# A change to a kernel

A Trainium2 kernel in raw Bass. Each change is traced through the code before it is run; then its result is given, and at the end why.

## The inputs

From the reference program:

~~~python
kernel_name = 'mk_gnn_preln_d2_gnn_r8_9b3e1d'
~~~

The reference program's inputs, by name, type and shape:

~~~text
x: float32 [6250, 64]
src: int32 [206250]
dst: int32 [206250]
edge_attr_64: float32 [206250, 64]
edge_weight: float32 [206250]
node_vec: float32 [6250]
node_vec1: float32 [6250, 1]
node_vec1_n2: float32 [6250, 1]
L0_gnn_gate_w1: float32 [4, 64, 128]
L0_gnn_gate_w2: float32 [4, 1, 64]
L0_gnn_msg_w1: float32 [4, 128, 128]
L0_gnn_msg_w2: float32 [4, 64, 128]
L1_gnn_prob_w: float32 [1, 64]
L1_gnn_review_score_w: float32 [1, 64]
L1_gnn_review_w: float32 [64, 64]
~~~

## The kernel

This version passes the check below. Parts that the changes do not touch are left out, as marked.

~~~python
import concourse.bass as bass
import numpy as np
from concourse import mybir
from contextlib import ExitStack
F32, F32R, I32 = mybir.dt.float32, mybir.dt.float32r, mybir.dt.int32
ALU = mybir.AluOpType
ACT = mybir.ActivationFunctionType
AX = mybir.AxisListType
P = 128
N = 6250
D = 64
E = 206250
H = 4
NT = -(-N // P)
NP = NT * P
# ... lines 16 to 28 left out
CH = 7
NCH = NT // CH
SLOPE = 0.2
EPS = 1e-5
ZW = ROWS * W0 // P // 5
HID = NK * P
WT = HID + 2
# ... lines 36 to 39 left out
RUN_BITS = 11
# ... lines 41 to 45 left out
assert P * RUN >= EP and RUN == 4 * B and NP <= 1 << FIELD
assert COPIES == 2 and NT % CH == 0 and NB >= 12 and NBW > NB - 4 and ROWS * W0 % (P * 5) == 0
def gnn(nc, x, src, dst, src_rows, dst_rows, dst_all, edge_attr, edge_weight, node_vec, node_vec1, node_vec1_n2,
        w1, gate_w2, msg_w2, prob_w, score_w, review_w, out):
    ctx = ExitStack()
    with ctx:
# ... lines 52 to 70 left out
        parts = [sb(f"parts{j}", [P, T, CH, W0]) for j in range(2)]
        first_squares = parts[0][:, :, :, :].rearrange("p a t w -> p (a t w)")[:, 0:NT * D].rearrange("p (t d) -> p t d", d=D)
        zeros = parts[1][:, :, :, :].rearrange("p a t w -> p (a t w)")[:, 0:ZW]
        x_sb = sb("x_sb", [P, NT, D])
        centered = sb("centered", [P, NT, D])
        table_sb = sb("table_sb", [P, NT, D + 1])
        stat = sb("stat", [P, 4, NT])
        pos_sb = sb("pos_sb", [P, NT])
        cj_sb = sb("cj_sb", [P, NT])
        ci_sb = sb("ci_sb", [P, NT])
        node_sb = sb("node_sb", [P, NT])
        ident = sb("ident", [P, P])
        spare = sb("spare", [P, 1])
        before = sb("before", [P, P])
# ... lines 85 to 102 left out
        w1_near = sb("w1_near", [P, HID])
# ... lines 104 to 106 left out
        h_parts = [parts[0][:, :, :, :].rearrange("p a t w -> p (a t w)")[:, 4 * WT:4 * WT + NT * D]
                   .rearrange("p (t d) -> p t d", d=D), table_sb[:, :, 0:D]]
        low_row = [parts[0][:, :, :, :].rearrange("p a t w -> p (a t w)")[:, 2 * j * WT:2 * (j + 1) * WT] for j in range(2)]
        tails = sb("tails", [P, NT, 2, 2])
# ... lines 111 to 126 left out
        near_parts = [window[j][:, 0:HID] for j in range(2)]
# ... lines 128 to 140 left out
        terms_quad = [terms0[0][:, :, :], terms0[1][:, :, :],
                      parts_flat[0][:, 4 * WT + NT * D:4 * WT + NT * D + T * W0].rearrange("p (t w) -> p t w", w=W0),
# ... lines 143 to 158 left out
        feat_at = 2 * CH * W0
# ... lines 160 to 176 left out
        inverse = sb("inverse", [P, CH, H])
        empty = sb("empty", [P, CH])
        shift = sb("shift", [P, NT])
        squares = work[:, 0:NT * D].rearrange("p (t d) -> p t d", d=D)
        mean = beta_scaled[:, 0:CH * D].rearrange("p (t d) -> p t d", d=D)
        feat_T = beta[0:D, :, :, :].rearrange("p t h d -> p (t h d)")[:, 0:CH * P].rearrange("d (t p) -> d t p", p=P)
# ... lines 183 to 201 left out
        sqrt_in = sem("sqrt_in")
        sqrt_out = sem("sqrt_out")
# ... lines 204 to 260 left out
        tail_step = sem("tail_step")
# ... lines 262 to 264 left out
        parts_split = sem("parts_split")
# ... lines 266 to 268 left out
        near_high_ready = sem("near_high_ready")
        near_low_ready = sem("near_low_ready")
        less_ready = sem("less_ready")
        x_in = sem("x_in")
# ... lines 273 to 275 left out
        tail_ready = sem("tail_ready")
# ... lines 277 to 380 left out
        LAYER0_STEPS = [0]
# ... lines 382 to 404 left out
        def _(sp):
            sp.dma_start(x_sb[:, :, :], nodes(x)).then_inc(x_in, 16)
# ... lines 407 to 411 left out
            sp.dma_start(dots_w[:, 0, :], prob_w.broadcast_to([P, D])).then_inc(loaded, 16)
            sp.dma_start(dots_w[:, 1, :], score_w.broadcast_to([P, D])).then_inc(loaded, 16)
            sp.dma_start(review_w_sb[:, :], review_w).then_inc(loaded, 16)
            for a in range(2):
                sp.dma_start(w1_near[a * D:(a + 1) * D, :], w1[0:D, :]).then_inc(loaded, 16)
# ... lines 417 to 427 left out
            def load0(b, half, j):
# ... lines 429 to 435 left out
                sp.dma_start(key_rows[j][:, :, :],
                             src_rows[bass.ds(b, 1)].broadcast_to([P, T, P])).then_inc(edge_in[j], 16)
            def load_index(b, a):
                sp.dma_start(src_pairs[a][:, :], by_src_dst[:, bass.ds(b * T, 2 * T)]).then_inc(index_in[a], 16)
            def load0_windows(b, quad, m):
# ... lines 441 to 450 left out
                sp.dma_start(dst_rows_sb[j][D:P, :, :],
                             by_src[bass.ds(b, 1)].broadcast_to([P - D, T, P])).then_inc(window_in[j], 16)
# ... lines 453 to 460 left out
            for t in range(NT):
# ... lines 462 to 478 left out
            with sp.If(fit):
                sp.wait_ge(lists_stored, 48)
                sp.wait_ge(pads_out, 16)
                sp.wait_ge(row_out[0], 16 * ((NT + 1) // 2))
                sp.wait_ge(row_out[1], 16 * (NT // 2))
                sp.wait_ge(high_out[0], 32 * ((NT + 1) // 2))
                sp.wait_ge(high_out[1], 32 * (NT // 2))
# ... lines 486 to 490 left out
            def read_sums0(c, copies):
                if c >= 2 and copies == 1:
                    sp.wait_ge(part_free, c - 1)
                elif c >= 2:
                    sp.wait_ge(x_summed, 2 * (c - 1))
                for t in range(copies):
                    sp.dma_start(parts[c % 2][:, t, :, :],
                                 nodes(sums0[t][0:NP, :])[:, c * CH:(c + 1) * CH, :]).then_inc(part_in[c % 2], 16)
# ... lines 499 to 506 left out
            with sp.If(fit):
# ... lines 508 to 511 left out
                for c in range(NCH):
                    read_sums0(c, 1)
            with sp.Else():
                for k in range(COPIES):
                    sp.wait_ge(scattered[k], added(NB))
                for c in range(NCH):
                    read_sums0(c, COPIES)
            for c in range(NCH):
                sp.wait_ge(table_ready, c + 1)
                sp.dma_start(nodes(src_table)[:, c * CH:(c + 1) * CH, :],
                             table_sb[:, c * CH:(c + 1) * CH, :]).then_inc(src_tabled, 16)
            def load1(b, half, j):
# ... lines 524 to 536 left out
                sp.dma_start(key_rows[j][:, :, :],
                             dst_rows[bass.ds(b, 1)].broadcast_to([P, T, P])).then_inc(edge_in1[j], 16)
# ... lines 539 to 554 left out
            def read_sums1(copies):
                for c in range(NCH):
                    if c == 0:
                        sp.wait_ge(sums1_landed, 1)
                    if c < 2:
                        sp.wait_ge(part_free, NCH)
                    else:
                        sp.wait_ge(part_free, NCH + c - 1)
                    for t in range(copies):
                        sp.dma_start(parts[c % 2][:, t, :, 0:W1],
                                     nodes(sums1[t][0:NP, :])[:, c * CH:(c + 1) * CH, :]).then_inc(part_in1[c % 2], 16)
            with sp.If(fit):
                sp.wait_ge(x_summed, 2 * NCH)
                sp.dma_start(nodes(x1_table), x_sb[:, :, :]).then_inc(x1_stored, 16)
                sp.dma_start(nodes(out), x_sb[:, :, :]).then_inc(out_set, 16)
# ... lines 570 to 573 left out
            with sp.Else():
                blocks(sp, load1)
                read_sums1(T)
                sp.wait_ge(chunk_out, NCH)
                sp.dma_start(nodes(out), x_sb[:, :, :]).then_inc(stored, 16)
                sp.wait_ge(stored, 16)
        @block.gpsimd
        def _(pool):
# ... lines 582 to 587 left out
            nc.gpsimd.tensor_copy(before[:, :], spare[:, 0:1].broadcast_to([P, P])).then_inc(made, 1)
# ... lines 589 to 591 left out
            nc.gpsimd.iota(node_sb[:, :], pattern=[[1, NT]], base=0, channel_multiplier=NT,
# ... lines 593 to 596 left out
            def gather0(b, half, j):
# ... lines 598 to 602 left out
                for t in range(T):
                    pool.indirect_dma_start(
                        out=ends[j][:, t, 0:D], out_offset=None, in_=row_table,
                        in_offset=bass.IndirectOffsetOnAxis(ap=src_sb[j][:, t:t + 1], axis=0)).then_inc(gathered[j], 16)
                    pool.indirect_dma_start(
                        out=ends[j][:, t, D:2 * D + 1], out_offset=None, in_=col_table,
                        in_offset=bass.IndirectOffsetOnAxis(ap=dst_sb[j][:, t:t + 1], axis=0)).then_inc(gathered[j], 16)
            def scatter_tile(b, j, t):
# ... lines 611 to 615 left out
                pool.indirect_dma_start(
                    out=sums0[k], out_offset=bass.IndirectOffsetOnAxis(ap=target[j][:, t:t + 1], axis=0),
                    in_=summed0[t][:, :], in_offset=None, compute_op=ALU.add).then_inc(scattered[k], 16)
# ... lines 619 to 635 left out
            def gather0_tiles(m, begin):
                for t in range(begin, begin + T // 2):
                    pool.indirect_dma_start(
                        out=ends[m][:, t, :], out_offset=None, in_=split_table,
                        in_offset=bass.IndirectOffsetOnAxis(ap=src_pairs[m // 2][:, m % 2 * T + t:m % 2 * T + t + 1],
                                                            axis=0)).then_inc(gathered0[m], 16)
            def add_rows(quad, m):
# ... lines 643 to 649 left out
                pool.dma_start(sums0[0][bass.ds(first, WIN0), :], quad_sum[m * WIN0:(m + 1) * WIN0, :],
                               accum_op=ALU.add).then_inc(quad_added, 16)
            def edges0_windows(b, quad, m):
                more = not (isinstance(b, int) and b >= NBW - 3)
                adds = m >= 2 and not first_four(b)
                if more:
                    gather0_windows(b + 3, quad + (m + 3) // 4, (m + 3) % 4)
                if adds:
                    add_rows(quad - 1, 2 * m - 4)
                if more:
                    gather0_tiles((m + 3) % 4, T // 2)
# ... lines 661 to 666 stand in the diff
                nc.gpsimd.tensor_copy(low_row[t % 2].rearrange("p (a w) -> p a w", a=2)[:, :, 0:2],
                                      tails[:, t, :, :]).then_inc(tail_ready, 1)
            fit = fits(pool)
            with pool.If(fit):
                pool.wait_ge(tables_split, 32)
                for b in range(3):
                    gather0_windows(b, 0, b)
                    gather0_tiles(b, T // 2)
                pool.wait_ge(zeroed, 16 * 5)
                fours(pool, edges0_windows)
                for m in range(2 * LAST_M - 2, 4):
# ... lines 678 to 689 left out
            with pool.If(fit):
                for c in range(NCH):
                    pool.wait_ge(part_in[c % 2], 16 * (c // 2 + 1))
                    pool.sem_inc(part_sum, 1)
            with pool.Else():
                for c in range(NCH):
                    pool.wait_ge(part_in[c % 2], 16 * COPIES * (c // 2 + 1))
                    nc.gpsimd.tensor_tensor(parts[c % 2][:, 0, :, :], parts[c % 2][:, 0, :, :],
                                            parts[c % 2][:, 1, :, :], ALU.add).then_inc(part_sum, 1)
            def gather1(b, half, j):
# ... lines 700 to 703 left out
                for t in range(T):
                    pool.indirect_dma_start(
                        out=ends1[j][:, t, :], out_offset=None, in_=src_table,
                        in_offset=bass.IndirectOffsetOnAxis(ap=src_sb[j][:, t:t + 1], axis=0)).then_inc(gathered1[j], 16)
            def scatter1(b, half, j):
                pool.wait_ge(dup_step1, 4 * b + 4)
                pool.wait_ge(summed1_ready, b + 1)
                for t in range(T):
                    wait(pool, scattered1[t], 16 * b)
                    settle(pool)
                    pool.indirect_dma_start(
                        out=sums1[t], out_offset=bass.IndirectOffsetOnAxis(ap=target[j][:, t:t + 1], axis=0),
                        in_=summed1[j][:, t, :], in_offset=None, compute_op=ALU.add).then_inc(scattered1[t], 16)
# ... lines 717 to 720 left out
            def gather1_windows(b, quad, half, m, odd):
# ... lines 722 to 726 left out
                for t in range(T):
                    pool.indirect_dma_start(
                        out=ends1_windows[m][:, t, :], out_offset=None, in_=src_table,
                        in_offset=bass.IndirectOffsetOnAxis(ap=src_quads[odd][:, m, t:t + 1], axis=0)).then_inc(gathered1w[m], 16)
            def edges1_windows(b, quad, half, m, odd):
                gather1_windows(b, quad, half, m, odd)
            pool.wait_ge(src_tabled, 16 * NCH)
            with pool.If(fit):
                quads(pool, edges1_windows)
            with pool.Else():
# ... lines 737 to 742 left out
                for c in range(NCH):
                    pool.wait_ge(part_in1[c % 2], 64 * (c // 2 + 1))
                    nc.gpsimd.tensor_tensor(parts[c % 2][:, 2, :, 0:W1], parts[c % 2][:, 2, :, 0:W1],
                                            parts[c % 2][:, 3, :, 0:W1], ALU.add).then_inc(part_sum1, 1)
        @block.scalar
        def _(act):
            def zero_sums1(t):
                act.dma_start(sums1[t].rearrange("(p a) w -> p a w", p=P),
                              zeros[:, 0:W1].unsqueeze(1).broadcast_to([P, ROWS // P, W1])).then_inc(zeroed1, 16)
            def zero_sums0(c, done):
# ... lines 753 to 760 stand in the diff
                nc.scalar.activation(scaled[k % NL][:, :], ps_hidden[k % NL][:, :], ACT.Copy,
                                     scale=SLOPE).then_inc(scaled_ready, 1)
            def scale_beta(b, half):
                act.wait_ge(second_done, NK * b + NK)
                wait(act, beta_ready, 2 * (b - 1) + half + 1)
                nc.scalar.activation(beta_scaled[:, half * B:(half + 1) * B], ps_beta[half][:, :], ACT.Copy,
                                     scale=SLOPE).then_inc(beta_scaled_ready, 1)
            def copy_sum(b, t):
                act.wait_ge(summed, 4 * b + t + 1)
                wait(act, scattered[t % COPIES], added(b - 1) + 16 * (t // COPIES + 1))
                nc.scalar.activation(summed0[t][:, :], ps_sum[:, 0:W0], ACT.Copy).then_inc(summed_ready, 1)
            def edges0(b, half, j):
# ... lines 773 to 783 left out
                nc.scalar.activation(alpha_scaled[:, :], ps_alpha[:, 0:T * H], ACT.Copy,
                                     scale=SLOPE).then_inc(alpha_scaled_ready, 1)
# ... lines 786 to 803 left out
            def scale_pair(b, a):
                act.wait_ge(pair_done, 2 * b + a + 1)
                wait(act, beta_ready, 2 * (b - 1) + a + 1)
                nc.scalar.activation(beta_scaled[:, a * B:(a + 1) * B], ps_beta[a][:, :], ACT.Copy,
                                     scale=SLOPE).then_inc(beta_scaled_ready, 1)
# ... lines 809 to 816 left out
            def scale_alpha(b):
                act.wait_ge(gates_turned, b + 1)
                wait(act, alpha_ready, b)
                nc.scalar.activation(alpha_scaled[:, :].rearrange("p (t c r) -> p t c r", c=2, r=2), alpha_turned, ACT.Copy,
                                     scale=SLOPE).then_inc(alpha_scaled_ready, 1)
# ... lines 822 to 855 left out
                        act.wait_ge(high_out[t % 2], 32 * (t // 2))
                    nc.scalar.activation(high_row[t % 2][k], project_bank(t, k)[:, 0:n], ACT.Copy).then_inc(high_ready, 1)
            def copy_low(t):
                for k, n in enumerate((B, HID - B)):
                    act.wait_ge(high_taken, 2 * t + k + 1)
                    if t >= 2:
                        act.wait_ge(row_out[t % 2], 16 * (t // 2))
                    nc.scalar.activation(low_row[t % 2][:, 2 + k * B:2 + k * B + n].bitcast(F32R), project_bank(t, k)[:, 0:n],
                                         ACT.Copy).then_inc(low_ready, 1)
            act.wait_ge(loaded, 16 * LOADS)
            nc.scalar.activation(near_parts[0], w1_near[:, :], ACT.Copy).then_inc(near_high_ready, 1)
# ... lines 867 to 882 stand in the diff
            act.wait_ge(zeros_set, 1)
            zero_sums0(0, zeroed)
            for n, (k, inward, of, _) in enumerate(TURNS[:-1]):
                for i in range(2):
                    act.wait_ge(sort_turned, 4 * n + i + 1)
                    if inward or k == SORT_BITS:
                        nc.scalar.activation(runs[1 - of][:, i * B:(i + 1) * B], turn_banks[i][:, :],
                                             ACT.Copy).then_inc(sort_moved, 1)
                    else:
                        nc.scalar.activation(runs[1 - of][:, i * B:(i + 1) * B], turn_banks[i][:, :],
                                             ACT.Copy, scale=signs[:, k - RUN_BITS:k - RUN_BITS + 1]).then_inc(sort_moved, 1)
            fit = fits(act)
            with act.If(fit):
                act.wait_ge(high_out[0], 32 * ((NT + 1) // 2))
                act.wait_ge(high_out[1], 32 * (NT // 2))
# ... lines 898 to 917 left out
            def root_chunk(c):
                act.wait_ge(var_ready, c + 1)
                nc.scalar.activation(stat[:, 2, c * CH:(c + 1) * CH], stat[:, 1, c * CH:(c + 1) * CH], ACT.Sqrt).then_inc(rooted, 1)
            def norm_chunk(c):
                act.wait_ge(shift_ready, c + 1)
                for t in range(c * CH, (c + 1) * CH):
                    nc.scalar.activation(centered[:, t, :], x_sb[:, t, :], ACT.Relu, bias=shift[:, t:t + 1],
                                         scale=stat[:, 3, t:t + 1]).then_inc(normed, 1)
            def square_chunk(c):
                act.wait_ge(x_summed, 2 * c + 2)
                for t in range(c * CH, (c + 1) * CH):
                    nc.scalar.activation(squares[:, t, :], x_sb[:, t, :], ACT.Square, bias=stat[:, 0, t:t + 1], scale=-float(D),
                                         accum_out=stat[:, 1, t:t + 1]).then_inc(squared, 1)
            for c in range(NCH + 1):
# ... lines 932 to 934 left out
                if c < NCH:
# ... lines 936 to 990 left out
            with act.Else():
                blocks(act, edges1)
                copy_sum1(NB - 1, 1)
                for c in range(NCH):
# ... lines 995 to 997 left out
                                         ACT.Copy).then_inc(feat_T_ready, 1)
                    nc.scalar.activation(feat_T[:, 4:CH, :].rearrange("d t p -> d (t p)"), ps_hidden[1][0:D, 0:(CH - 4) * P],
                                         ACT.Copy).then_inc(feat_T_ready, 1)
        @block.vector
        def _(dve):
            def link(ins):
                LAYER0_STEPS[0] += 1
                ins.then_inc(step, 1)
                dve.wait_ge(step, LAYER0_STEPS[0])
            nc.vector.memset(zeros, 0.0).then_inc(zeros_set, 1)
# ... lines 1008 to 1036 stand in the diff
                nc.vector.tensor_tensor(equal[j][:, :, :], key_rows[j][:, :, :],
                                        keys[j][:, :].unsqueeze(2).broadcast_to([P, T, P]),
                                        ALU.is_equal).then_inc(here, 1)
                dve.wait_ge(here, 4 * b + 1)
                nc.vector.tensor_tensor(earlier[:, :, :], equal[j][:, :, :].bitcast(F32),
                                        before[:, :].unsqueeze(1).broadcast_to([P, T, P]), ALU.mult).then_inc(here, 1)
                dve.wait_ge(here, 4 * b + 2)
                nc.vector.tensor_reduce(out=earlier_max[:, :], in_=earlier[:, :, :], axis=AX.X,
                                        op=ALU.max).then_inc(here, 1)
                dve.wait_ge(here, 4 * b + 3)
                before_target()
# ... lines 1048 to 1064 left out
            def weigh_beta(b, j):
                dve.wait_ge(beta_ready, 2 * b + 2)
                dve.wait_ge(weight_ready, b + 1)
                nc.vector.tensor_tensor(
                    terms0[j][:, :, 0:H * D].rearrange("p t (h d) -> p t h d", h=H), beta[:, :, :, :],
                    terms0[j][:, :, H * D:H * D + H].unsqueeze(3).broadcast_to([P, T, H, D]),
                    ALU.mult).then_inc(terms_ready, 1)
# ... lines 1072 to 1084 left out
            def edges0(b, half, j):
# ... lines 1086 to 1106 left out
                nc.vector.tensor_tensor(terms0[j][:, :, H * D:H * D + H], alpha_exp[:, :, :],
                                        ends[j][:, :, 2 * D:2 * D + 1].broadcast_to([P, T, H]),
                                        ALU.mult).then_inc(weight_ready, 1)
# ... lines 1110 to 1131 left out
            def spread_weights(b, quad, m):
# ... lines 1133 to 1135 left out
                nc.vector.tensor_tensor(terms_quad[m][:, :, H * D:H * D + H], alpha_exp[:, :, :],
                                        ends[m][:, :, 2 * D:2 * D + 1].broadcast_to([P, T, H]),
                                        ALU.mult).then_inc(weight_ready, 1)
            def weigh_pair(b, a, m):
                dve.wait_ge(beta_turned, 2 * b + a + 1)
                dve.wait_ge(weight_ready, b + 1)
                nc.vector.tensor_tensor(
                    terms_quad[m][:, :, a * 2 * D:(a + 1) * 2 * D].rearrange("p t (h d) -> p t h d", d=D),
                    ps_beta[a][:, :].rearrange("p (t h d) -> p t h d", t=T, d=D),
                    terms_quad[m][:, :, H * D + 2 * a:H * D + 2 * a + 2].unsqueeze(3).broadcast_to([P, T, 2, D]),
                    ALU.mult).then_inc(terms_ready, 1)
            def match_src(b, quad, m):
                if m == 0:
                    wait(dve, summed, quad)
                nc.vector.tensor_tensor(hot_quad[m], columns[:, 0:WIN0].unsqueeze(1).broadcast_to([P, T, WIN0]),
                                        src_offset[:, bass.ds(b * T, T)].unsqueeze(2).broadcast_to([P, T, WIN0]),
# ... lines 1152 to 1182 left out
            nc.vector.tensor_scalar(first_dst[:, :], dst_all_sb.rearrange("p (w e) -> p w e", e=T)[0:1, :, 0], float(NP - WIN), None,
# ... lines 1184 to 1187 left out
            nc.vector.tensor_copy(tails[:, :, :, 0], node_sb[:, :].unsqueeze(2).broadcast_to([P, NT, 2])).then_inc(tail_step, 1)
# ... lines 1189 to 1193 left out
            nc.vector.tensor_scalar(signs[:, 0:7], lane[:, 0:7], -2.0, 1.0, ALU.mult, ALU.add).then_inc(signs_step, 1)
# ... lines 1195 to 1203 left out
            nc.vector.tensor_scalar(runs[0], runs[1], signs[:, 0:1], None, ALU.mult).then_inc(sort_step, 1)
# ... lines 1205 to 1207 left out
            at = 0
# ... lines 1209 to 1216 left out
            def order_pairs(out, of, turned):
                for o, op in zip(out, (ALU.min, ALU.max)):
                    sorted_by[0] += 1
                    if turned:
                        nc.vector.scalar_tensor_tensor(out=o, in0=of[1], scalar=-1.0, in1=of[0], op0=ALU.mult,
# ... lines 1222 to 1232 left out
            def offsets_of_targets():
                dve.wait_ge(firsts_spread, 1)
                nc.vector.tensor_tensor(offset[:, :].rearrange("p (w e) -> p w e", e=4 * T), dst_fours,
                                        ps_sum[:, 0:NB].rearrange("p (w a) -> p w a", a=4)[:, :, 0:1]
                                        .broadcast_to([P, NB // 4, 4 * T]), ALU.subtract).then_inc(fits_step, 1)
            def steps_of_quads():
# ... lines 1239 to 1242 left out
                nc.vector.tensor_tensor(carry_at[:, 1:NQ], quad_firsts[:, 1:NQ], carry_from[:, :], ALU.subtract).then_inc(carry_step, 1)
            def furthest_offset():
                dve.wait_ge(fits_step, 3)
                nc.vector.tensor_reduce(out=reach[:, 1:2], in_=offset[:, :], axis=AX.X, op=ALU.max).then_inc(fits_step, 1)
            def nearest_offset():
                nc.vector.tensor_reduce(out=reach[:, 2:3], in_=offset[:, :], axis=AX.X, op=ALU.min).then_inc(fits_step, 1)
            def reach_of_quads():
                dve.wait_ge(carry_step, 3)
                nc.vector.tensor_reduce(out=reach[:, 7:8], in_=carry_at[:, :], axis=AX.X, op=ALU.min).then_inc(carry_step, 1)
# ... lines 1252 to 1254 left out
                nc.vector.tensor_tensor(carry_at[:, :], spare[:, 0:1].broadcast_to([P, NQ]), carry_at[:, :], ALU.subtract).then_inc(carry_step, 1)
                dve.wait_ge(carry_step, 6)
                nc.vector.tensor_scalar(carry_at[:, :], carry_at[:, :], float(NP), None, ALU.subtract).then_inc(carry_step, 1)
            def split_far_weights():
                dve.wait_ge(w_high_ready, 1)
                for j in range(2):
                    nc.vector.tensor_tensor(window[j][0:D, 0:HID], w1_far[0:D, :], w1_high[0:D, :].bitcast(F32),
                                            ALU.subtract).then_inc(w_low_ready, 1)
            def turn_runs(n, k, inward, of):
                assert TURNS[n] == (k, inward, of, sorted_by[0])
                if n == 1:
                    split_far_weights()
                elif n == 2:
                    offsets_of_targets()
                elif n == 3:
                    steps_of_quads()
                elif n == 4:
                    furthest_offset()
                elif n == 5:
                    nearest_offset()
                elif n == 6:
                    reach_of_quads()
                for i in range(2, 4):
                    dve.wait_ge(sort_turned, 4 * n + i + 1)
                    sorted_by[0] += 1
                    if inward or k == SORT_BITS:
                        nc.vector.tensor_copy(runs[1 - of][:, i * B:(i + 1) * B], turn_banks[i][:, :]).then_inc(sort_step, 1)
                    else:
                        nc.vector.tensor_scalar(runs[1 - of][:, i * B:(i + 1) * B], turn_banks[i][:, :],
# ... lines 1284 to 1292 stand in the diff
                    run = (1 << (k - RUN_BITS)) if inward and k < SORT_BITS else None
                    at = sort_pass(at, 1 << i, run, turned=inward and i == k - RUN_BITS - 1)
            assert at == 0 and TURNS[-1][2:] == (at, sorted_by[0])
            dve.wait_ge(sort_step, sorted_by[0])
            nc.vector.tensor_scalar(runs[1].bitcast(I32), runs[0].bitcast(I32), FIELD, FIELD_MASK,
                                    ALU.logical_shift_right, ALU.bitwise_and).then_inc(src_listed, 1)
            dve.wait_ge(src_listed, 1)
            src_blocks = runs[1].bitcast(I32).rearrange("q (a e) -> q a e", e=B)
            nc.vector.tensor_reduce(out=block_ends[:, 0, :], in_=src_blocks, axis=AX.X, op=ALU.min).then_inc(ends_step, 1)
            nc.vector.tensor_reduce(out=block_ends[:, 1, :], in_=src_blocks, axis=AX.X, op=ALU.max).then_inc(ends_step, 1)
            dve.wait_ge(ends_step, 1)
            nc.vector.tensor_copy(block_first[:, :], block_ends[:, 0, :]).then_inc(firsts_listed, 1)
            for a in range(4):
                nc.vector.tensor_scalar(beta_scaled[:, a * P:(a + 1) * P], ident[:, :], block_ends[:, 0, a:a + 1], None,
                                        ALU.mult).then_inc(spread_in, 1)
            nc.vector.memset(beta_scaled[:, 4 * P:5 * P], 1.0).then_inc(spread_in, 1)
            dve.wait_ge(ends_step, 2)
            nc.vector.tensor_tensor(reach[:, 3:7], block_ends[:, 1, :], block_ends[:, 0, :], ALU.subtract).then_inc(ends_step, 1)
            dve.wait_ge(ends_step, 3)
            dve.wait_ge(fits_step, 5)
            nc.vector.tensor_scalar(reach[:, 3:7], reach[:, 3:7], float(WIN - WIN0), None, ALU.add).then_inc(ends_step, 1)
            nc.vector.tensor_scalar(reach[:, 2:3], reach[:, 2:3], -1.0, float(WIN - 1), ALU.mult, ALU.add).then_inc(ends_step, 1)
            dve.wait_ge(ends_step, 5)
            nc.vector.tensor_reduce(out=reach[:, 0:1], in_=reach[:, 1:7], axis=AX.X, op=ALU.max).then_inc(reach_ready, 1)
            def field_of(bank, shift):
                tiles = bank[:, :].bitcast(I32).rearrange("p (c q) -> p q c", q=P)[:, 0:NQ, :]
                return (tiles, shift, FIELD_MASK, ALU.logical_shift_right, ALU.bitwise_and)
# ... lines 1320 to 1332 left out
            for i in range(4):
                nc.vector.tensor_tensor(src_offset[:, :].rearrange("p (q c) -> p q c", c=4 * T)[:, :, 4 * i:4 * i + 4],
                                        src_lists[:, :, 4 * i:4 * i + 4],
                                        ps_sum[:, i * P:i * P + NQ].unsqueeze(2).broadcast_to([P, NQ, T]),
                                        ALU.subtract).then_inc(field_step, 1)
            dve.wait_ge(reach_turned, 1)
            dve.wait_ge(field_step, 8)
            nc.vector.tensor_reduce(out=reach[0:1, 7:8], in_=ps_alpha[0:1, 0:P], axis=AX.X,
                                    op=ALU.max).then_inc(fits_step, 1)
            dve.wait_ge(fits_step, 6)
            nc.vector.tensor_scalar(fits_sb[:, :], reach[0:1, 7:8], float(WIN - 1), None,
# ... lines 1344 to 1355 left out
            with dve.Else():
                dve.wait_ge(tables_split, 32)
                nc.vector.tensor_copy(table_sb[:, :, 0:D], centered[:, :, :]).then_inc(tables_back, 1)
# ... lines 1359 to 1363 left out
            def variance(c):
                dve.wait_ge(squared, CH * (c + 1))
                nc.vector.tensor_scalar(stat[:, 1, c * CH:(c + 1) * CH], stat[:, 1, c * CH:(c + 1) * CH], 1.0 / D ** 3, EPS,
                                        ALU.mult, ALU.add).then_inc(var_ready, 1)
            def weigh_chunk(c):
                q = parts[c % 2]
                dve.wait_ge(part_sum, c + 1)
                link(nc.vector.scalar_tensor_tensor(out=inverse[:, :, :], in0=q[:, 0, :, W0 - 1:W0].broadcast_to([P, CH, H]),
                                                   scalar=0.0, in1=q[:, 0, :, H * D:H * D + H], op0=ALU.is_equal, op1=ALU.add))
                link(nc.vector.reciprocal(inverse[:, :, :], inverse[:, :, :]))
                link(nc.vector.tensor_scalar(inverse[:, :, :], inverse[:, :, :], 1e-16, 1.0 / H, ALU.add, ALU.mult))
                nc.vector.tensor_tensor(q[:, 1, :, 0:H * D].rearrange("p t (h d) -> p t h d", h=H),
                                        q[:, 0, :, 0:H * D].rearrange("p t (h d) -> p t h d", h=H),
                                        inverse[:, :, :].unsqueeze(3).broadcast_to([P, CH, H, D]), ALU.mult).then_inc(part_free, 1)
            def shift_chunk(c):
                at = slice(c * CH, (c + 1) * CH)
                dve.wait_ge(rooted, c + 1)
                link(nc.vector.reciprocal(stat[:, 3, at], stat[:, 2, at]))
                nc.vector.scalar_tensor_tensor(out=shift[:, at], in0=stat[:, 0, at], scalar=-1.0 / D, in1=stat[:, 3, at],
                                               op0=ALU.mult, op1=ALU.mult).then_inc(shift_ready, 1)
            def add_pairs(c):
                q = parts[c % 2]
                dve.wait_ge(part_free, c + 1)
                link(nc.vector.tensor_tensor(q[:, 1, :, 0:2 * D], q[:, 1, :, 0:2 * D], q[:, 1, :, 2 * D:4 * D], ALU.add))
            def add_chunk(c):
                q = parts[c % 2]
                x_chunk = x_sb[:, c * CH:(c + 1) * CH, :]
                link(nc.vector.tensor_tensor(q[:, 1, :, 0:D], q[:, 1, :, 0:D], q[:, 1, :, D:2 * D], ALU.add))
                nc.vector.tensor_tensor(x_chunk, x_chunk, q[:, 1, :, 0:D], ALU.add).then_inc(x_summed, 1)
            def sum_chunk(c):
                x_chunk = x_sb[:, c * CH:(c + 1) * CH, :]
                dve.wait_ge(x_summed, 2 * c + 1)
                nc.vector.tensor_reduce(out=stat[:, 0, c * CH:(c + 1) * CH], in_=x_chunk, axis=AX.X, op=ALU.add).then_inc(x_summed, 1)
            def table_chunk(c):
                dve.wait_ge(normed, CH * (c + 1))
                nc.vector.tensor_tensor(table_sb[:, c * CH:(c + 1) * CH, 0:D], centered[:, c * CH:(c + 1) * CH, :],
                                        cj_sb[:, c * CH:(c + 1) * CH].unsqueeze(2).broadcast_to([P, CH, D]),
                                        ALU.mult).then_inc(table_ready, 1)
            link(nc.vector.tensor_copy(table_sb[:, :, D:D + 1], cj_sb[:, :].unsqueeze(2)))
            for c in range(NCH + 2):
                if c < NCH:
                    weigh_chunk(c)
                    add_pairs(c)
                if 1 <= c <= NCH:
                    variance(c - 1)
                if c < NCH:
                    add_chunk(c)
                if 1 <= c <= NCH:
                    shift_chunk(c - 1)
                if c < NCH:
# ... lines 1414 to 1416 left out
            def edges1(b, half, j):
                def before_equal():
# ... lines 1419 to 1421 left out
                    elif b < 2:
# ... lines 1423 to 1431 left out
                for a in range(2):
                    nc.vector.tensor_tensor(products[:, a, :, :], feat[j][:, :, :],
                                            dots_w[:, a, :].unsqueeze(1).broadcast_to([P, T, D]),
                                            ALU.mult).then_inc(dot_step, 1)
                wait(dve, gates_ready, b)
                for a in range(2):
                    dve.wait_ge(dot_step, 4 * b + 1 + a)
                    nc.vector.tensor_reduce(out=dots[:, a, :], in_=products[:, a, :, :], axis=AX.X,
                                            op=ALU.add).then_inc(dot_step, 1)
                find_targets(b, j, dst_sb, dup_step1, before_equal, before_target)
                dve.wait_ge(gates_ready, b + 1)
                nc.vector.tensor_tensor(feat_gate[:, :], gates[:, 1, :], attn[j][:, :], ALU.mult).then_inc(terms1_step, 1)
# ... lines 1444 to 1446 left out
                nc.vector.tensor_tensor(terms1[j][:, :, 0:D], ends1[j][:, :, 0:D],
                                        gates[:, 0, :].unsqueeze(2).broadcast_to([P, T, D]), ALU.mult).then_inc(terms1_step, 1)
                dve.wait_ge(terms1_step, 4 * b + 2)
                nc.vector.tensor_tensor(feat_gate[:, :].unsqueeze(2), feat_gate[:, :].unsqueeze(2),
                                        ends1[j][:, :, D:D + 1], ALU.mult).then_inc(terms1_step, 1)
                dve.wait_ge(terms1_step, 4 * b + 3)
                nc.vector.tensor_tensor(terms1[j][:, :, D:W1], feat[j][:, :, :],
                                        feat_gate[:, :].unsqueeze(2).broadcast_to([P, T, D]), ALU.mult).then_inc(terms1_step, 1)
            def edge_gates(b, half, m, odd):
# ... lines 1456 to 1460 left out
                for a in range(2):
                    nc.vector.tensor_tensor(products[:, a, :, :], feat_quads[odd][:, m, :, :],
                                            dots_w_ps[:, a, :].unsqueeze(1).broadcast_to([P, T, D]),
                                            ALU.mult).then_inc(dot_step, 1)
                wait(dve, gates_ready, b)
                for a in range(2):
                    dve.wait_ge(dot_step, 4 * b + 1 + a)
                    nc.vector.tensor_reduce(out=dots[:, a, :], in_=products[:, a, :, :], axis=AX.X,
                                            op=ALU.add).then_inc(dot_step, 1)
            def finish_rows(quad, half, odd):
# ... lines 1471 to 1474 left out
                nc.vector.scalar_tensor_tensor(out=out_rows[odd], in0=sum_projected, scalar=ci_windows[odd][:, 0:1],
                                               in1=x_windows[odd], op0=ALU.mult, op1=ALU.add).then_inc(out_ready, 1)
# ... lines 1477 to 1480 left out
            def edges1_windows(b, quad, half, m, odd):
# ... lines 1482 to 1488 left out
                nc.vector.tensor_tensor(hot_four[m], columns_ps.unsqueeze(1).broadcast_to([P, T, WIN]),
                                        offset[:, bass.ds(b * T, T)].unsqueeze(2).broadcast_to([P, T, WIN]),
                                        ALU.is_equal).then_inc(hot_ready, 1)
                dve.wait_ge(gates_ready, b + 1)
                nc.vector.tensor_tensor(feat_gate_ps, gates_ps[:, 1, :], attn_quads[odd][:, m, :], ALU.mult).then_inc(terms1_step, 1)
                dve.wait_ge(gathered1w[m], 64 * (quad + 1))
                nc.vector.tensor_tensor(terms1_windows[m][:, :, 0:D], ends1_windows[m][:, :, 0:D],
                                        gates_ps[:, 0, :].unsqueeze(2).broadcast_to([P, T, D]), ALU.mult).then_inc(terms1_step, 1)
                dve.wait_ge(terms1_step, 4 * b + 2)
                nc.vector.tensor_tensor(feat_gate_ps.unsqueeze(2), feat_gate_ps.unsqueeze(2),
                                        ends1_windows[m][:, :, D:D + 1], ALU.mult).then_inc(terms1_step, 1)
                dve.wait_ge(terms1_step, 4 * b + 3)
                nc.vector.tensor_tensor(terms1_windows[m][:, :, D:W1], feat_quads[odd][:, m, :, :],
                                        feat_gate_ps.unsqueeze(2).broadcast_to([P, T, D]), ALU.mult).then_inc(terms1_step, 1)
            def add_copies(c):
                q = parts[c % 2]
                dve.wait_ge(part_in1[c % 2], 64 * (c // 2 + 1))
                nc.vector.tensor_tensor(q[:, 0, :, 0:W1], q[:, 0, :, 0:W1], q[:, 1, :, 0:W1], ALU.add).then_inc(copies_added, 1)
                dve.wait_ge(part_sum1, c + 1)
                dve.wait_ge(copies_added, 2 * c + 1)
                nc.vector.tensor_tensor(q[:, 0, :, 0:W1], q[:, 0, :, 0:W1], q[:, 2, :, 0:W1], ALU.add).then_inc(copies_added, 1)
                dve.wait_ge(copies_added, 2 * c + 2)
            def finish_chunk(c):
# ... lines 1512 to 1514 left out
                nc.vector.tensor_tensor(mean[:, :, :], q[:, 0, :, 0:D],
                                        ps_sum[:, 0:CH * D].rearrange("p (t d) -> p t d", t=CH), ALU.add).then_inc(mean_step, 1)
                dve.wait_ge(mean_step, c + 1)
                nc.vector.tensor_tensor(mean[:, :, :], mean[:, :, :],
                                        ci_sb[:, c * CH:(c + 1) * CH].unsqueeze(2).broadcast_to([P, CH, D]),
                                        ALU.mult).then_inc(part_free, 1)
                dve.wait_ge(part_free, NCH + c + 1)
                nc.vector.tensor_tensor(x_sb[:, c * CH:(c + 1) * CH, :], x_sb[:, c * CH:(c + 1) * CH, :],
                                        mean[:, :, :], ALU.add).then_inc(chunk_out, 1)
# ... lines 1524 to 1528 left out
            with dve.Else():
                blocks(dve, edges1)
                for c in range(NCH):
                    finish_chunk(c)
        @block.tensor
        def _(pe):
# ... lines 1535 to 1564 left out
            def second_product(b, k):
# ... lines 1566 to 1570 left out
                for t in range(T):
                    if k < 2:
                        o, w = ps_alpha[:, t * H + 2 * k:t * H + 2 * k + 2], gate_w2_sb[:, k, 0:2]
                    else:
                        at = (t % 2) * H * D + (k - 2) * D
                        o, w = ps_beta[t // 2][:, at:at + D], msg_w2_sb[:, k - 2, :]
# ... lines 1577 to 1585 left out
            def gate_product(b):
                pe.wait_ge(hidden_ready, NK * b + 2)
                wait(pe, gates_copied, b)
                for f in range(2):
                    for c in range(2):
                        at = (2 * f + c) * WIN0
                        last = nc.tensor.matmul(ps_alpha[at:at + WIN0, 0:2 * P], gate_w2_sb[:, c, :],
# ... lines 1593 to 1664 left out
                if not is_last(b):
                    transpose_ends(b + 1, half + j, 1 - j)
                second_product(b, 4)
                if begun:
                    sum_tile(b - 1, 3, 1 - j)
                second_product(b, 5)
            pe.wait_ge(made, 7)
            pe.wait_ge(loaded, 16 * LOADS)
            pe.wait_ge(fits_step, 1)
            pe.wait_ge(firsts_ready, 1)
            nc.tensor.matmul(ps_sum[:, 0:NB], ones[:, :], first_dst[:, :], start=True,
# ... lines 1676 to 1681 stand in the diff
                last.then_inc(h_turned, 1)
            def project(t):
                pe.wait_ge(h_T_ready, t + 1)
                for k, n in enumerate((B, HID - B)):
                    wait(pe, low_ready, 2 * (t - 2) + k + 1)
                    o = project_bank(t, k)[:, 0:n]
                    nc.tensor.matmul(o, h_T[t % 2][:, :], near_parts[0][:, k * B:k * B + n], start=True, stop=False)
                    nc.tensor.matmul(o, h_T[t % 2][:, :], near_parts[1][:, k * B:k * B + n], start=False,
                                     stop=True).then_inc(projected, 1)
            def project_rest(t):
                for k, n in enumerate((B, HID - B)):
                    pe.wait_ge(high_ready, 2 * t + k + 1)
                    o = project_bank(t, k)[:, 0:n]
                    nc.tensor.matmul(o, h_T[t % 2][:, :], near_parts[0][:, k * B:k * B + n], start=True, stop=False)
# ... lines 1696 to 1702 stand in the diff
            pe.wait_ge(less_ready, 1)
            project(0)
            for t in range(NT):
                if t + 1 < NT:
                    project(t + 1)
                project_rest(t)
                if t + 2 < NT:
                    turn_column(t + 2)
            pe.wait_ge(low_ready, 2 * NT)
            def turn_run(of, steps):
                pe.wait_ge(sort_step, steps)
# ... lines 1714 to 1781 left out
            def project_sums(c):
                pe.wait_ge(copies_added, 2 * c + 2)
                wait(pe, feat_T_ready, 2 * c)
                for t in range(CH):
# ... lines 1786 to 1788 left out
                pe.wait_ge(feat_T_ready, 2 * c + 2)
                wait(pe, mean_step, c)
                for t in range(CH):
                    last = nc.tensor.matmul(ps_sum[:, t * D:(t + 1) * D], feat_T[:, t, :], review_w_sb[:, :],
                                            start=True, stop=True)
                last.then_inc(review_done, 1)
            with pe.If(fit):
                quads(pe, edges1_windows)
                turn_window(NQ - 1)
                project_window(NQ - 1)
            with pe.Else():
# ... lines 1800 to 1806 stand in the diff
    import concourse.bacc as bacc
    from concourse.bass_utils import run_bass_kernel_spmd
    def padded(a, n, value=0):
        a = np.asarray(a)
        return np.concatenate([a, np.full((n - a.shape[0],) + a.shape[1:], value, a.dtype)])
    src, dst = padded(src, EP, N), padded(dst, EP, N)
    first = np.concatenate([np.asarray(L0_gnn_gate_w1).reshape(2 * P, P), np.asarray(L0_gnn_msg_w1).reshape(4 * P, P)])
    arrays = {
        "x": padded(x, NP),
        "src": src.reshape(NB, P, T), "dst": dst.reshape(NB, P, T),
        "src_rows": src.reshape(NB, P, T).transpose(0, 2, 1), "dst_rows": dst.reshape(NB, P, T).transpose(0, 2, 1),
# ... lines 1818 to 1820 left out
        "node_vec": padded(node_vec, NP, 1).reshape(P, NT),
        "node_vec1": padded(node_vec1, NP).reshape(P, NT),
        "node_vec1_n2": padded(node_vec1_n2, NP).reshape(P, NT),
# ... lines 1824 to 1836 left out
~~~

## The check

Each version is built for the chip and then run in the instruction-level simulator with its race detector on. The run must end, and the outputs must be finite and agree with the reference within bounds. A version can fail by a data race, a semaphore race, a deadlock, NaN or inf, wrong values, a read of memory that it has not written, or a refusal by the build. The simulator fills memory that was never written with NaN and refuses most reads of bytes that still belong to an earlier tile.

## Change 1, to the kernel above

~~~diff
--- before.py
+++ after.py
@@ -661,6 +661,7 @@
                 if adds:
                     add_rows(quad - 1, 2 * m - 3)
             pool.wait_ge(tail_step, 2)
+            pool.wait_ge(sqrt_out, NT)
             for t in range(NT):
                 if t >= 2:
                     pool.wait_ge(row_out[t % 2], 16 * (t // 2))
@@ -753,8 +754,17 @@
                 flat = sums0[c].rearrange("(p a) w -> p (a w)", p=P)
                 for k in range(5):
                     act.dma_start(flat[:, k * ZW:(k + 1) * ZW], zeros).then_inc(done, 16)
+            act.wait_ge(x_in, 16)
             act.wait_ge(sqrt_in, 1)
+            for t in range(NT):
+                nc.scalar.activation(first_squares[:, t, :], x_sb[:, t, :], ACT.Square, bias=stat[:, 0, t:t + 1],
+                                     scale=-float(D), accum_out=stat[:, 1, t:t + 1]).then_inc(sqrt_out, 1)
+            act.wait_ge(sqrt_in, 2)
             nc.scalar.activation(stat[:, 2, :], stat[:, 1, :], ACT.Sqrt).then_inc(sqrt_out, 1)
+            def first_norm(c):
+                for t in range(c * CH, (c + 1) * CH):
+                    nc.scalar.activation(centered[:, t, :], x_sb[:, t, :], ACT.Relu, bias=shift[:, t:t + 1],
+                                         scale=stat[:, 3, t:t + 1]).then_inc(sqrt_out, 1)
             def scale_chunk(b, k):
                 act.wait_ge(hidden_done, NK * b + k + 1)
                 wait(act, hidden_ready, NK * b + k + 1 - NL)
@@ -867,16 +877,21 @@
             act.wait_ge(made, 7)
             nc.scalar.activation(less[:, :], ident[:, :], ACT.Copy, scale=-1.0).then_inc(less_ready, 1)
             nc.scalar.activation(w1_high[:, :], w1_far[:, :], ACT.Copy).then_inc(w_high_ready, 1)
+            act.wait_ge(sqrt_in, 3)
+            first_norm(0)
+            first_norm(1)
             copy_column(0)
             copy_column(1)
             copy_high(0)
             for t in range(NT):
                 copy_low(t)
+                if t % 4 == 0 and t // 4 + 2 < NCH:
+                    first_norm(t // 4 + 2)
                 if t + 2 < NT:
                     copy_column(t + 2)
                 if t + 1 < NT:
                     copy_high(t + 1)
-            act.wait_ge(parts_split, 2)
+            act.wait_ge(parts_split, 2 * NCH)
             act.wait_ge(step, STEPS_TABLE0)
             act.dma_start(nodes(split_table)[:, :, 0:D], h_parts[0]).then_inc(tables_split, 16)
             act.dma_start(nodes(split_table)[:, :, D:2 * D + 1], table_sb[:, :, :]).then_inc(tables_split, 16)
@@ -1008,29 +1023,30 @@
             nc.vector.memset(gate_w2_sb[:, :, :], 0.0).then_inc(weights_set, 1)
             for m in range(4):
                 link(nc.vector.memset(terms_quad[m][:, :, W0 - 1:W0], 1.0))
-            def norm():
-                def wide(k):
-                    return stat[:, k, :].unsqueeze(2).broadcast_to([P, NT, D])
-                link(nc.vector.tensor_reduce(out=stat[:, 0, :], in_=x_sb[:, :, :], axis=AX.X, op=ALU.add))
-                link(nc.vector.tensor_scalar(stat[:, 0, :], stat[:, 0, :], 1.0 / D, None, ALU.mult))
-                link(nc.vector.tensor_tensor(centered[:, :, :], x_sb[:, :, :], wide(0), ALU.subtract))
-                link(nc.vector.tensor_tensor(first_squares, centered[:, :, :], centered[:, :, :], ALU.mult))
-                link(nc.vector.tensor_reduce(out=stat[:, 1, :], in_=first_squares, axis=AX.X, op=ALU.add))
-                nc.vector.tensor_scalar(stat[:, 1, :], stat[:, 1, :], 1.0 / D, EPS, ALU.mult, ALU.add).then_inc(sqrt_in, 1)
-                dve.wait_ge(sqrt_out, 1)
-                link(nc.vector.reciprocal(stat[:, 3, :], stat[:, 2, :]))
-                link(nc.vector.tensor_tensor(centered[:, :, :], centered[:, :, :], wide(3), ALU.mult))
-                link(nc.vector.tensor_scalar(centered[:, :, :], centered[:, :, :], 0.0, None, ALU.max))
             dve.wait_ge(x_in, 16)
-            norm()
-            nc.vector.tensor_copy(h_parts[0].bitcast(F32R), centered[:, :, :]).then_inc(parts_split, 1)
-            dve.wait_ge(parts_split, 1)
-            nc.vector.tensor_tensor(h_parts[1], centered[:, :, :], h_parts[0], ALU.subtract).then_inc(parts_split, 1)
+            nc.vector.tensor_reduce(out=stat[:, 0, :], in_=x_sb[:, :, :], axis=AX.X, op=ALU.add).then_inc(sqrt_in, 1)
             dve.wait_ge(loaded, 16 * LOADS)
             link(nc.vector.tensor_copy(table_sb[:, :, D:D + 1], pos_sb[:, :].unsqueeze(2)))
-            assert LAYER0_STEPS[0] == STEPS_TABLE0
-            dve.wait_ge(near_high_ready, 1)
-            nc.vector.tensor_tensor(near_parts[1], w1_near[:, :], near_parts[0].bitcast(F32), ALU.subtract).then_inc(near_low_ready, 1)
+            def first_variance():
+                dve.wait_ge(sqrt_out, NT)
+                nc.vector.tensor_scalar(stat[:, 1, :], stat[:, 1, :], 1.0 / D ** 3, EPS, ALU.mult, ALU.add).then_inc(sqrt_in, 1)
+            def first_shift():
+                dve.wait_ge(sqrt_out, NT + 1)
+                link(nc.vector.reciprocal(stat[:, 3, :], stat[:, 2, :]))
+                assert LAYER0_STEPS[0] == STEPS_TABLE0
+                nc.vector.scalar_tensor_tensor(out=shift[:, :], in0=stat[:, 0, :], scalar=-1.0 / D, in1=stat[:, 3, :],
+                                               op0=ALU.mult, op1=ALU.mult).then_inc(sqrt_in, 1)
+            def split_near_weights():
+                dve.wait_ge(near_high_ready, 1)
+                nc.vector.tensor_tensor(near_parts[1], w1_near[:, :], near_parts[0].bitcast(F32),
+                                        ALU.subtract).then_inc(near_low_ready, 1)
+            def split_chunk(c):
+                at = slice(c * CH, (c + 1) * CH)
+                dve.wait_ge(sqrt_out, NT + 1 + CH * (c + 1))
+                nc.vector.tensor_copy(h_parts[0][:, at, :].bitcast(F32R), centered[:, at, :]).then_inc(parts_split, 1)
+                dve.wait_ge(parts_split, 2 * c + 1)
+                nc.vector.tensor_tensor(h_parts[1][:, at, :], centered[:, at, :], h_parts[0][:, at, :],
+                                        ALU.subtract).then_inc(parts_split, 1)
             dve.wait_ge(made, 7)
             def find_targets(b, j, keys, here, before_equal, before_target):
                 before_equal()
@@ -1284,9 +1300,20 @@
                                                 signs[:, k - RUN_BITS:k - RUN_BITS + 1], None, ALU.mult).then_inc(sort_step, 1)
                 dve.wait_ge(sort_moved, 2 * n + 2)
                 return 1 - of
+            passed = 0
             for k in range(1, RUN_BITS + 1):
                 for i in range(k - 1, -1, -1):
                     at = sort_pass(at, 1 << i, (1 << k) if k < RUN_BITS else None, length=kept(1 << k))
+                    passed += 1
+                    if passed == 4:
+                        first_variance()
+                    elif passed == 5:
+                        first_shift()
+                        split_near_weights()
+                    elif passed == 8:
+                        split_chunk(0)
+                    elif passed >= 9 and (passed - 9) % 6 == 0 and (passed - 9) // 6 + 1 < NCH:
+                        split_chunk((passed - 9) // 6 + 1)
             for n, (k, inward, _, _) in enumerate(TURNS[:-1]):
                 at = turn_runs(n, k, inward, at)
                 for i in passes(k, inward):
@@ -1676,6 +1703,8 @@
                              stop=True).then_inc(firsts_spread, 1)
             def turn_column(t):
                 wait(pe, h_T_ready, t - 1)
+                if t % CH == 0:
+                    pe.wait_ge(parts_split, 2 * (t // CH) + 2)
                 for a in range(2):
                     last = nc.tensor.matmul(column_bank(t)[a * D:(a + 1) * D, 0:P], h_parts[a][:, t, :], ident[:, :],
                                             start=True, stop=True)
@@ -1696,7 +1725,6 @@
                     nc.tensor.matmul(o, h_T[t % 2][:, :], near_parts[1][:, k * B:k * B + n], start=False, stop=False)
                     nc.tensor.matmul(o, less[:, :], high_row[t % 2][k], start=False,
                                      stop=True).then_inc(high_taken, 1)
-            pe.wait_ge(parts_split, 2)
             turn_column(0)
             turn_column(1)
             pe.wait_ge(near_low_ready, 1)
@@ -1800,7 +1828,7 @@
                 blocks(pe, edges1)
                 for c in range(NCH):
                     project_sums(c)
-NORM_STEPS = 8
+NORM_STEPS = 1
 STEPS_TABLE0 = 4 + NORM_STEPS + 1
 def kernel(x, src, dst, edge_attr_64, edge_weight, node_vec, node_vec1, node_vec1_n2, L0_gnn_gate_w1,
            L0_gnn_gate_w2, L0_gnn_msg_w1, L0_gnn_msg_w2, L1_gnn_prob_w, L1_gnn_review_score_w, L1_gnn_review_w):
~~~

### Trace

1. The diff, in order.
 - Pool: a new `pool.wait_ge(sqrt_out, NT)` before the tail copies into `low_row`.
 - Scalar, early: a wait on `x_in`; NT Square activations into `first_squares` (parts[0]) and `stat[:, 1, t]`; then `sqrt_in` 2, Sqrt into `stat[:, 2]`; `first_norm(c)` writes `centered` and increments `sqrt_out`.
 - Scalar, later: a wait on `sqrt_in` 3, first_norm(0) and (1), first_norm(2..6) inside the copy loop, and a `parts_split` target of 2*NCH.
 - Vector: `norm()` is removed; only the row sum and the table column copy remain up front. `first_variance`, `first_shift`, `split_near_weights` and `split_chunk` become functions.
 - Vector sort: these functions are called by the count `passed`.
 - PE: `turn_column` waits on `parts_split` per chunk; the single wait goes.
 - `NORM_STEPS` goes from 8 to 1.

2. Sizes. NT = 49, CH = 7 and NCH = 7. `second_product(b, 5)` is the last of the printed calls, so NK = 6, HID = 768, WT = 770. In parts[0], `first_squares` covers elements 0..3135, `low_row[0]` 0..1539, `low_row[1]` 1540..3079, `h_parts[0]` 3080..6215, and `terms_quad[2]` starts at 6216. The squares therefore overlap both low rows and the first 56 elements of `h_parts[0]`. The memsets of `terms_quad[2]` do not touch them.

3. Arithmetic. `stat[:, 0]` now holds the sum S. The Square gives (S - D*x)^2, whose sum is D^2 times the sum of squared deviations; times 1/D^3 this is the variance, then EPS is added. `shift` is -S/D * rstd, and Relu(x*rstd + shift) equals the old clamped normalisation. Padded rows have x = 0 and root EPS, so they stay finite. The Trainium skill page on ScalarE gives `func(scale * in + bias)` with [128,1] pointer operands and an accumulator output, so the operands are legal. All are fp32 in SBUF.

4. Statistics chain. The row sum raises `sqrt_in` to 1 and Scalar waits for it. The 49 Squares raise `sqrt_out` to 49. `first_variance` waits for 49, rewrites `stat[:, 1]`, and raises `sqrt_in` to 2. Sqrt waits for 2 and raises `sqrt_out` to 50. `first_shift` waits for 50.
 Is the Vector read of `stat[:, 0]` in `first_shift` ordered after its own earlier write? Vector never waits on `sqrt_in`, and the skill's VectorE page warns that its drain does not protect a same-engine read after write. But Vector waits for `sqrt_out`, which Scalar raised after `act.wait_ge(sqrt_in, 1)`, so completion of the sum is implied. The reciprocal into `stat[:, 3]` is followed by `link`'s wait before the next read. `sqrt_in` reaches 3 only when `shift` is written, and Scalar waits for 3. Each semaphore has a single producing engine, so no other increment meets a wait.

5. Do the low rows get overwritten by late Squares, now that Vector does not write them? The first outside writer is Pool's tail copy, after `sqrt_out` 49, when every Square has completed. Scalar's `copy_low` comes after `sqrt_in` 2, which itself followed `sqrt_out` 49. `split_chunk(0)` writes from element 3080 only after 50 + 7 = 57. All three overlaps are ordered.

6. Step count. Links up to the assert: four `terms_quad` memsets, the table column, the reciprocal, which is 6. STEPS_TABLE0 = 4 + 1 + 1 = 6. The setup lines between are partly left out; those printed use `tail_step`, `signs_step` and `sort_step`, not `link`. The Scalar wait for step 6 covers the column copy, the fifth link.

7. The chunk schedule. There are 11*12/2 = 66 passes. Variance is at 4, shift and near weights at 5, chunk 0 at 8, and chunks 1..6 at 9, 15, 21, 27, 33, 39. All seven are issued. `split_chunk(0)` waits for 57, `split_chunk(1)` for 64, a middle one (c = 3) for 78, and the last for 99 = 49 + 1 + 49, exactly the final count. Its local `at` does not change the outer `at`.
 `parts_split` goes 1, 2 for chunk 0, up to 13, 14 for chunk 6. The inner wait `2 * c + 1` covers the read of `h_parts[0]` by the subtraction.

8. Does Scalar wait for Vector while Vector waits for Scalar at the start? Scalar stops at `sqrt_in` 2; Vector reaches pass 4 after setup and needs only the Squares. Scalar then does Sqrt, waits for `loaded`, and copies `near_parts[0]`, raising `near_high_ready`. `first_shift` precedes `split_near_weights`, so `sqrt_in` 3 is raised without `near_high_ready`. Scalar then gives norms 0 and 1 before any PE-dependent wait. No cycle is found here. The left-out setup lines before the sort could hold a wait on Scalar, but none is printed.

9. Does the copy loop cycle? first_norm(2) follows copy_low(0), which needs `high_taken` from project_rest(0). PE needs columns 0 and 1 (chunk 0, pass 8), `near_low_ready` (pass 5) and `less_ready` (raised before the `sqrt_in` 3 wait). All come before pass 15's wait.
 Middle: PE issues turn_column(14) at loop t = 12 and needs chunk 2, whose norm followed copy_low(0). turn_column(21) at t = 19 needs the norm after copy_low(4). Last: turn_column(42) at t = 40 needs norm 6, after copy_low(16). Norms always lead PE.
 copy_low(16) also needs SP's `row_out`, hence Pool's tails; these wait for `tail_step` 2, raised before the sort, and `sqrt_out` 49. SP's row loop is left out in part. Vector's later `sort_turned` waits already depend on PE's `low_ready` of 98, so that loop cannot need anything beyond the first turn. The printed lines show no loop.

10. PE reads. `pe.wait_ge(parts_split, 2 * (t // CH) + 2)` at t = 0, 7, 14, ..., 42 asks for 2, 4, ..., 14. Columns are issued in rising t, so t = 1..6 inherit it. A concurrent split writes another chunk of the same tensors, at disjoint addresses.

11. Table stores. Scalar waits for 14 and for step 6 before sending `h_parts[0]` and `table_sb` to `split_table`. The final subtraction is at pass 39 and complete at 14. The Else branch's read of `centered` follows `tables_split`.

12. Later reuse. Layer 1 rewrites `stat`, `shift` and `centered`. Vector has waited for `sqrt_out` 99 by then, so all first_norm reads are complete. `x_sb` was read by Scalar before the same count.
 `split_near_weights` now runs among sort passes. `split_far_weights` also writes `window[j]`, but at turn 1, after turn 0's `sort_turned`, which PE gives only after every projection. The order stays: near weights, projections, far weights.
 Could sort scratch lie on data that now lives longer? `runs` is defined in left-out lines; `centered`, `h_parts`, `x_sb`, `w1_near`'s product and the low rows were already in use beside the sort, and `stat` and `shift` are separate allocations. `w1_near` has its own allocation too.

13. Weighing. No race, miscount or cycle follows from the printed lines. The riskiest new access is the Square output over the low rows and the start of `h_parts[0]`; `pool.wait_ge(sqrt_out, NT)` closes it for Pool, and the wait for 57 closes it for Vector. The remaining doubt is a left-out wait or link in the setup. The forecast is that the version passes.

Verdict before the run: it passes the check (chance of passing: 85 in 100).

### Result

The version passed the check. It also gave the right result on a Trainium2 chip.

## Why change 1 passed

A near version failed with a data race:

~~~text
RaceCondition: Single-core race (core 0)
WRITE(parts0) without proper synchronization with prior op WRITE(parts0) which is Activation instruction #1, but this WRITE is only synchronized with Activation instructions through #0.
Prior Instruction I-2854 : ACT Activation wait:S[sqrt_in]>=1 out=[dt.float32@parts0_set:[[7308, 128], [1, 64]], dt.float32@stat_set+49:[[196, 128], [1, 1]]] in=[dt.float32@x_sb_set:[[3136, 128], [1, 64]], dt.float32@stat_set:[[196, 128], [1, 1]], -64, 0] func=ActivationFunctionType.Square  update:S[sqrt_out]++1
[cut]
~~~

From that version to this one:

~~~diff
--- before.py
+++ after.py
@@ -662,4 +662,5 @@
                     add_rows(quad - 1, 2 * m - 3)
             pool.wait_ge(tail_step, 2)
+            pool.wait_ge(sqrt_out, NT)
             for t in range(NT):
                 if t >= 2:
~~~

The easiest place to break is the storage `first_squares` shares with `low_row`, both views of `parts[0]`. The Squares fill elements 0 to 3135. Pool's tail copies write elements 0:2 and 770:772 for even `t`, and the matching places of `low_row[1]`, from 1540, for odd `t`.

In the old kernel Vector wrote and read the squares inside `norm()`, each step under `link`, before the printed increment of `tail_step`. So Pool's `pool.wait_ge(tail_step, 2)` covered them. Now Scalar writes the squares, and Vector first waits for them in `first_variance`, at pass 4, after that increment. `tail_step` therefore says nothing about the Squares.

The line that restores the order is `pool.wait_ge(sqrt_out, NT)`: each Square adds one, and Sqrt, which could make a 50th, itself follows all 49. Without it, the near version raced. The message names an Activation with Square, reading `x_sb` and writing `parts0` from offset 0, which is the `t = 0` Square, as the prior write. The later WRITE(parts0) is not named; likely it is Pool's tail copy, because that wait is the only line that differs. `split_chunk(0)`, which writes over the last 56 elements of the squares, waits for 57 by itself. The rule comes from the message and code: a cross-engine overwrite needs a wait that implies the earlier write completed.

The trace in hindsight. The forecast was right. Step 5 decided it, using the overlap found in step 2: it named Pool's tail copy as the first outside writer and `sqrt_out` 49 as its guard, which is what the near version's race shows. The recount holds: 6 links, 66 passes, `sqrt_out` ending at 99, `parts_split` at 14, and 56 shared elements at the start of `h_parts[0]`.

Steps 6, 8, 9 and 12 leaned in part on left-out lines: other `link` calls, setup waits, the second `tail_step` increment, SP's row loop and the place of `runs`. The pass settles that none of these broke the simulator run, and the chip run separately gave the right result.

To carry over. When a computation into shared scratch moves from one engine to another, check every later writer of that storage: a semaphore raised by the old engine may no longer imply that the writes are complete.
